# A change to a kernel

A Trainium2 kernel in raw Bass. Each change is traced through the code before it is run; then its result is given, and at the end why.

## The kernel

This version passes the check below. Parts that the changes do not touch are left out, as marked.

~~~python
from contextlib import ExitStack
import numpy as np
import concourse.bass as bass
from concourse import mybir
ALU = mybir.AluOpType
ACT = mybir.ActivationFunctionType
F32 = mybir.dt.float32
F32R = mybir.dt.float32r
I32 = mybir.dt.int32
AX_X = mybir.AxisListType.X
P = 128
T, D = 4096, 256
KD = D // P
H, DH = 8, 32
# ... lines 15 to 25 left out
GK = GQ + PAST
# ... lines 27 to 33 left out
E, HID = 8, 704
TT = T // P
NB = (2 * T + E * (P - 1)) // P
NB_MIN = 2 * T // P
HALF = HID // 2
HCH = -(-HID // P)
HIDP = HCH * P
GU_COLS = KD * 2 * HID
WC = GU_COLS + HCH * D
NRING = 3
HI, LO = 0, 1
PASSES = ((HI, HI), (HI, LO), (LO, HI))
# ... lines 46 to 57 left out
NWARM = 6
# ... lines 59 to 71 left out
NEAR = ((0, 0), (1, 0), (1, 1), (2, 1), (2, 2))
# ... lines 73 to 80 left out
    before = blk[PAST:][None, :] - blk[:, None]
# ... lines 82 to 96 left out
def program(nc, x, pos_t, wq, wk, wv, wpost, wrel, dim_scale, norm_w, router_t, w_raw, alpha, const_d,
            xn_d, bd_d, w_split, out):
    with ExitStack() as ctx:
        cursor = [-(-nc.sbuf_base // 32) * 32]
        def sb(name, shape, dt=F32, at=None):
            n = 4 * int(np.prod(shape[1:]))
            if at is None:
                at = cursor[0]
                cursor[0] += -(-n // 32) * 32
            return nc.alloc_sbuf_tensor_at(name, shape, dt, offset=at)
        def sem(name):
            return ctx.enter_context(nc.semaphore(name))
        psum = ctx.enter_context(nc.psum_tensor("psum", [P, 8, 512], F32))
# ... lines 110 to 132 left out
        ident_m = turns[:, 0:P]
# ... lines 134 to 142 left out
        first_win = sb("first_win", [P, NWIN, D],
                       at=raw_at + (2 * KD * D + -(-(P + (2 + len(NEAR)) * GK) // 8) * 8) * 4)
        xn_all = sb("xn_all", [P, TT, D], at=ring_at)
        xn_m = sb("xn_m", [P, TT, D], F32R, at=ring_at)
        x_all = sb("x_all", [P, TT, D], at=ring_at + 2 * 2 * WC * 4)
        spare_at = cursor[0]
        spare = sb("spare", [P, 15, D])
        def tile8(i):
            return spare[:, i, :].rearrange("p (t e) -> p t e", e=E)
# ... lines 152 to 156 left out
        at, at_m, off = {}, {}, 0
        for name, n in sizes.items():
            at[name] = arena[:, off:off + n]
            at_m[name] = arena_m[:, off:off + n]
            off += n
        win = at["win"].rearrange("p (b d) -> p b d", b=NWIN + 1)
# ... lines 163 to 165 left out
        xw = at["xw"].rearrange("p (b d) -> p b d", b=NXW)
        xnT = at["xnT"].rearrange("p (b k n) -> p b k n", b=2, k=KD)
        qT = at["qT"].rearrange("p (b k n) -> p b k n", b=4, k=KD)
        kT = at["kT"].rearrange("p (b k n) -> p b k n", b=4, k=KD)
        v1 = at["v1"].rearrange("p (b h n) -> p b h n", b=5, h=H)
        bd = at["bd"].rearrange("p (b n h) -> p b n h", b=2, h=H)
        spread = at["rep"].rearrange("p (b h n) -> p b h n", b=2, h=H)
        relT = at["relT"].rearrange("p (b k n) -> p b k n", b=2, k=KD)
        shifted = at["shb"].rearrange("p (b a n h) -> p b a n h", b=2, h=H, a=2)
        ex = at["ex"].rearrange("p (b h n) -> p b h n", b=2, h=H)
        o_sb = at["o"].rearrange("p (h n) -> p h n", h=H)
        res = at["res"].rearrange("p (b d) -> p b d", b=2)
# ... lines 178 to 180 left out
        xT = sb("xT", [P, 2, 2, KD, P], F32R, at=arena_at)
        hT = sb("hT", [P, 2, 2, HCH, P], F32R, at=arena_at + 4 * 4 * KD * P)
        assert 4 * KD * P + 4 * HCH * P <= sum(list(sizes.values())[:list(sizes).index("rep")])
        sg = spare[:, 0:6, :].rearrange("p t n -> p (t n)")[:, 0:2 * HID].rearrange("p (b n) -> p b n", b=2)
        hb = spare[:, 6:12, :].rearrange("p t n -> p (t n)")[:, 0:2 * HIDP].rearrange("p (b n) -> p b n", b=2)
        hb_m = sb("hb_m", [P, 2, HIDP], F32R, at=spare_at + 6 * D * 4)
        y = spare[:, 12:14, :]
        mv = sb("mv", [P, TT, 2])
        mean, var = mv[:, :, 0], mv[:, :, 1]
        st6 = spare[:, 13, 0:TT * 6].rearrange("p (t n) -> p t n", n=6)
        small = sb("small", [P, 8, TT])
        e8 = sb("e8", [P, 8, E])
        e8i = sb("e8i", [P, 3, E], I32)
        sl_i = sb("sl_i", [P, 4, TT], I32)
        al = sb("al", [P, 2])
        be = spare[0:1, 0:3, :].rearrange("p a n -> p (a n)")[:, 0:NB * E].rearrange("p (n e) -> p n e", e=E)
# ... lines 197 to 208 stand in the diff
        s_const = sem("s_const")
        s_turns = sem("s_turns")
        s_tr = sem("s_tr")
        s_dim = sem("s_dim")
        s_small = sem("s_small")
# ... lines 214 to 232 left out
        s_xnst = [sem(f"s_xnst{i}") for i in range(5)]
        s_sst = sem("s_sst")
# ... lines 235 to 240 stand in the diff
        s_inv = sem("s_inv")
        s_tab = sem("s_tab")
# ... lines 243 to 252 left out
        s_rtw = sem("s_rtw")
# ... lines 254 to 289 left out
        s_h = sem("s_h")
        s_ht = sem("s_ht")
        s_hta = sem("s_hta")
        s_htb = sem("s_htb")
        s_htl = sem("s_htl")
        s_dn = sem("s_dn")
        s_y = sem("s_y")
# ... lines 297 to 303 stand in the diff
        XCH = TT // 4
        X0 = XCH // 2
        PARTS = [(0, X0), (X0, XCH)] + [(i * XCH, (i + 1) * XCH) for i in range(1, TT // XCH)]
# ... lines 307 to 312 left out
        def piece(n):
            return E - 1 - n // NPC, slice(n % NPC * PC, (n % NPC + 1) * PC)
        def split_slot(e):
            return e if e < NRING else 1 if e >= E - 2 else e % 2
# ... lines 317 to 321 left out
        NSPL = E * NPC
        CHUNKS = [(0, X0), (X0, XCH), (XCH, 2 * XCH), (2 * XCH, TT)]
        ON_ACT = [t for t in range(TT) if t < X0 or t >= 2 * XCH and t % 4 >= 2]
        ON_POOL = [t for t in range(TT) if t not in ON_ACT]
        S_D = {1: 0, 2: 2, 3: 5}
        def normalised(eng, t):
            if t in ON_ACT:
                eng.wait_ge(s_xn, ON_ACT.index(t) + 1)
            else:
                eng.wait_ge(s_xnd, ON_POOL.index(t) + 1)
        XN_STORED = {3: 7, 4: 9}
        def logit_tiles(s):
            return range(TPS * (s - S_L), TPS * (s - S_L + 1)) if 0 <= s - S_L < TT // TPS else range(0)
# ... lines 335 to 366 left out
        def stage(eng, blocks, b, work):
            if 0 <= b < NB_MIN:
                work(b)
            elif NB_MIN <= b < NB:
                with eng.If(blocks > b):
                    work(b)
        block = ctx.enter_context(nc.Block())
        @block.sync
        def _(sp):
            def load_part(i):
                first, last = PARTS[i]
                sp.dma_start(x_all[:, first:last, :], tile_rows(x, i)).then_inc(s_x[i], 16)
            load_part(0)
            sp.dma_start(turns_raw[:, :], const_d[:, C_ID:C_FIRST + len(NEAR) * GK]).then_inc(s_tr, 16)
            sp.dma_start(vp_raw[:, WV, :, :], wv.rearrange("(k p) e -> p k e", p=P)).then_inc(s_wv, 16)
            for i, w in enumerate((wq, wk)):
                sp.dma_start(att_w[:, i, :, :], w.rearrange("(k p) e -> p k e", p=P)).then_inc(s_attw, 16)
            sp.dma_start(pos_s[:, :, :], pos_t.rearrange("(k p) e -> p k e", p=P)).then_inc(s_rb, 16)
            sp.dma_start(wrel_s, wrel.rearrange("(k p) e -> p k e", p=P)).then_inc(s_rb, 16)
            sp.wait_ge(s_ini, 6)
            for g in range(NWIN):
                for tile, first, row, n in near_rows(g):
# ... lines 389 to 395 stand in the diff
            def rows_stored(done, g):
                for i, (first, last) in enumerate(PARTS):
                    if max(g * GQ - PAST, 0) < last * P and (g + 1) * GQ > first * P:
                        sp.wait_ge(done[i], 16)
            def load_window(g):
                b = window(g)
                if b < NWIN and g >= 2 * NWIN:
                    sp.wait_ge(s_t, g - NWIN + 1)
                    sp.wait_ge(s_xs, g - NWIN + 1)
                if g < NTILE:
                    for tile, first, row, n in near_rows(g):
                        normalised(sp, tile)
                        sp.dma_start(win[row:row + n, b, :], xn_all[first:first + n, tile, :]).then_inc(s_win[b], 16)
                    return
                rows_stored(s_xnst, g)
                sp.dma_start(win[0:PAST + tokens(g), b, :],
                             xn_d[g * GQ - PAST:g * GQ + tokens(g), 0:D]).then_inc(s_win[b], 16)
            def load_x(g):
                if g >= NXW:
                    sp.wait_ge(s_r2, g - NXW + 1)
                sp.dma_start(xw[PAST:PAST + tokens(g), g % NXW, :], x[g * GQ:g * GQ + tokens(g), :]).then_inc(
                    s_xr[g % NXW], 16)
            def flat_out(g):
                sp.wait_ge(s_bde, g + 1)
                sp.dma_start(bd_d[g], bd[0:GQ, g % 2, :, :].rearrange("q n h -> q (n h)")).then_inc(s_bdw[g % 2], 16)
            def shift_in(g):
                b = g % 2
                sp.wait_ge(s_bdw[b], 16 * (g // 2 + 1))
                if g >= 2:
                    sp.wait_ge(s_rep, g - 1)
# ... lines 426 to 429 left out
                sp.dma_start(dst[0:r, 0:half], src[0:NODD, :, half:2 * half]).then_inc(s_band[b], 16)
                sp.dma_start(dst[0:r, half:2 * half], src[0:NODD, :, 0:half]).then_inc(s_band[b], 16)
                sp.dma_start(dst[r:GQ, :], src[NODD:GB]).then_inc(s_band[b], 16)
            def load_expert(e, i):
                sp.wait_ge(s_w, 1 + 16 * ((e - NRING) * LPE + i))
                half, cols = i // NPC, slice(i % NPC * PC, (i % NPC + 1) * PC)
                sp.dma_start(w_ring[:, e % NRING, half, cols].bitcast(F32), w_split[e, :, half, cols]).then_inc(s_w, 16)
            load_x(0)
            load_x(1)
            for s in range(NG + NSTEP):
# ... lines 440 to 447 left out
                if 5 <= s:
                    g = s - 5
                    sp.wait_ge(s_r2, g + 1)
                    sp.dma_start(out[g * GQ:g * GQ + tokens(g), :], res[PAST:PAST + tokens(g), g % 2, :]).then_inc(
# ... lines 452 to 454 left out
            sp.wait_ge(s_tab, 7)
            for i in range(PCS):
                sp.wait_ge(s_wst[i], 16 * split_stores(NSPL + i))
            for e in range(NRING, E):
                done = sp.value_load(first_blk[0:1, e - 2:e - 1], min_val=1, max_val=NB)
                sp.wait_ge(s_dn, done)
                for i in range(LPE):
                    load_expert(e, i)
            sp.wait_ge(s_w, 1 + 16 * (E - NRING) * LPE)
            for i in range(2):
                sp.wait_ge(s_out[i], 16 * stores(NG - 1, i))
        @block.gpsimd
        def _(pool):
# ... lines 468 to 484 left out
            def gather(b):
                if b >= NXG:
                    pool.wait_ge(s_h, b - NXG + 1)
# ... lines 488 to 493 left out
            pool.memset(v1[:, :, :, DH:HV], 1.0).then_inc(s_ini, 1)
# ... lines 495 to 509 left out
            pool.dma_start(x_all[:, PARTS[1][0]:PARTS[1][1], :], tile_rows(x, 1)).then_inc(s_x[1], 16)
            pool.dma_start(const[:, :], const_d[:, 0:NC]).then_inc(s_const, 16)
            pool.wait_ge(s_attw, 32)
            pool.dma_start(x_all[:, PARTS[2][0]:PARTS[2][1], :], tile_rows(x, 2)).then_inc(s_x[2], 16)
# ... lines 514 to 557 left out
            blocks = pool.value_load(in_use[0:1, 0:1], min_val=NB_MIN, max_val=NB)
            for i in range(2):
                pool.wait_ge(s_out[i], 16 * stores(NG - 1, i))
            for b in range(NB):
                stage(pool, blocks, b + NXG, gather)
                stage(pool, blocks, b, scatter)
            total = pool.value_load(in_use[0:1, 1:2], min_val=16 * NB_MIN, max_val=16 * NB)
            pool.wait_ge(s_sc, total)
        @block.scalar
        def _(act):
# ... lines 568 to 576 left out
            def normalise(first, last):
                for t in range(first, last):
                    act.activation(xn_all[:, t, :], x_all[:, t, :], ACT.Identity, bias=small[:, 6, t:t + 1],
                                   scale=small[:, 2, t:t + 1]).then_inc(s_xn, 1)
            def store_xn(i):
                first, last = PARTS[i]
                for t in range(last - 4, last):
                    normalised(act, t)
# ... lines 585 to 589 left out
            def load_raw(n):
                if n < NSPL:
# ... lines 592 to 595 left out
                        act.wait_ge(s_t, NWIN)
                        act.wait_ge(s_xs, NWIN)
# ... lines 598 to 615 stand in the diff
                under = piece_under(n)
                if under is not None:
                    act.wait_ge(s_wst[under % PCS], 16 * split_stores(under + PCS))
                act.wait_ge(s_raw[n % NST], 16 * (n // NST + 1))
                act.activation(w_ring[:, split_slot(e), HI, cols], raw[:, n % NST, :], ACT.Copy).then_inc(s_hi, 1)
            def round_vp(i, loaded):
                act.wait_ge(loaded, 16)
                act.activation(vp_w[:, HI, i, :, :], vp_raw[:, i, :, :], ACT.Copy).then_inc(s_vph, 1)
            def load_part(i):
                first, last = PARTS[i]
                act.dma_start(x_all[:, first:last, :], tile_rows(x, i)).then_inc(s_x[i], 16)
# ... lines 627 to 630 left out
            def round_x(b):
# ... lines 632 to 634 left out
                loaded = act.value_load(blk_load[0:1, b:b + 1], min_val=1, max_val=1 + 16 * LPE * (E - NRING))
                act.wait_ge(s_w, loaded)
                for k in range(KD):
                    ins = act.activation(xT[:, b % 2, HI, k, :], psum[:, x_bank(b), k * P:(k + 1) * P], ACT.Copy,
                                         scale=nwp[:, k:k + 1])
                ins.then_inc(s_xte, 1)
            def evac_x(g):
# ... lines 642 to 645 left out
                act.activation(xv[:, HI, :, :], turned, ACT.Copy)
                act.activation(xnT[:, g % 2, :, :], turned, ACT.Copy).then_inc(s_te, 1)
            def repeat(g):
# ... lines 649 to 653 left out
                act.activation(spread[0:GQ, g % 2, :, 0:CTX],
                               shifted[0:GQ, g % 2, :, :, :].rearrange("p a n h -> p h (a n)"), ACT.Copy).then_inc(s_rep, 1)
# ... lines 656 to 658 left out
            for s in range(NG + NSTEP):
                lt = logit_tiles(s)
# ... lines 661 to 664 left out
                if s == S_R + 1:
                    act.wait_ge(s_ra, 1)
                    act.activation(tile8(2), tile8(1), ACT.Exp).then_inc(s_ea, 1)
# ... lines 668 to 679 left out
                for i in (2, 3):
                    if s == S_D[i] + 1:
# ... lines 682 to 689 stand in the diff
                    act.wait_ge(s_v, s + 1)
                    if s == 0:
# ... lines 692 to 694 left out
                    act.activation(v1[0:GK, s % 5, :, 0:DH], psum[0:GK, 5, 0:D].rearrange("p (h n) -> p h n", h=H),
                                   ACT.Copy).then_inc(s_ve, 1)
                if s + 1 < NG:
                    evac_x(s + 1)
# ... lines 699 to 705 stand in the diff
                        act.wait_ge(s_q0, 1)
                    if s >= 4:
                        act.wait_ge(s_s, s - 3)
                    act.activation(qT[:, s % 4, :, :], psum[:, 0, 0:KD * GQ].rearrange("p (k n) -> p k n", k=KD),
                                   ACT.Copy, scale=q_scale[:, 0:1]).then_inc(s_qe, 1)
# ... lines 711 to 718 stand in the diff
                    if t in ON_ACT:
                        normalise(t, t + 1)
# ... lines 721 to 737 left out
            def silu(b):
                act.wait_ge(s_gt, b + 1)
                if b >= 2:
                    act.wait_ge(s_h, b - 1)
                act.activation(sg[:, b % 2, :].rearrange("p (a n) -> p a n", a=2), psum[:, 0:2, 0:HALF],
                               ACT.Silu, scale=xg[:, b % NXG, D:D + 1]).then_inc(s_sg, 1)
            def round_h(b):
                act.wait_ge(s_ht, b + 1)
                if b >= 2:
                    act.wait_ge(s_dn, b - 1)
                act.activation(hT[:, b % 2, HI, :, :].rearrange("p (a k) n -> p a (k n)", a=2),
                               psum[:, 4:6, 0:3 * P], ACT.Copy).then_inc(s_hta, 1)
            blocks = act.value_load(in_use[0:1, 0:1], min_val=NB_MIN, max_val=NB)
            for b in range(NB + 1):
                if b > 1:
                    stage(act, blocks, b + 1, round_x)
                stage(act, blocks, b, silu)
                if b == 1:
                    stage(act, blocks, b + 1, round_x)
                stage(act, blocks, b - 1, round_h)
        @block.vector
        def _(dve):
            chain = [0]
            def link(ins):
                chain[0] += 1
                ins.then_inc(s_rt, 1)
                dve.wait_ge(s_rt, chain[0])
            def row(i, shape):
# ... lines 766 to 771 stand in the diff
                        if t == part[0]:
                            dve.wait_ge(s_x[n], 16)
                    ins = dve.bn_stats(st6[:, t, :], x_all[:, t, :])
# ... lines 775 to 804 left out
            def positions():
                dve.wait_ge(s_rel, 1)
                for i in range(HC):
                    rows = slice(DH * i, DH * (i + 1))
                    dve.tensor_copy(rel_bd[rows, :, i, :],
                                    psum[rows, 3, 0:KD * NPOS].rearrange("p (k n) -> p k n", k=KD)).then_inc(s_qs, 1)
            def softplus():
# ... lines 812 to 819 left out
                link(dve.tensor_tensor(q_scale[:, 6:7], q_scale[:, 6:7], q_scale[:, 3:4], ALU.mult))
                link(dve.scalar_tensor_tensor(out=q_scale[:, 6:7], in0=q_scale[:, 1:2], scalar=0.0,
# ... lines 822 to 830 stand in the diff
                yield
                dve.wait_ge(s_ea, 3)
                link(dve.tensor_reduce(small[:, 1, :], tile8(2), AX_X, ALU.add))
                link(dve.reciprocal(small[:, 1, :], small[:, 1, :]))
                link(dve.tensor_tensor(tile8(3), tile8(2), row(1, S8), ALU.mult))
                eidx = const[:, C_EXP:C_EXP + E].rearrange("p (a e) -> p a e", a=1).to_broadcast(S8)
                def best(prob, row_of):
                    link(dve.tensor_reduce(small[:, row_of, :], prob, AX_X, ALU.max))
                def first_of(prob, row_of):
                    link(dve.tensor_tensor(tile8(8), prob, row(row_of, S8), ALU.is_equal))
                    link(dve.scalar_tensor_tensor(out=tile8(9), in0=tile8(8), scalar=-float(E), in1=eidx,
                                                  op0=ALU.mult, op1=ALU.add))
                def hot_of(hot):
                    link(dve.tensor_reduce(small[:, 7, :], tile8(9), AX_X, ALU.min))
                    link(dve.tensor_scalar(small[:, 7, :], small[:, 7, :], float(E), None, ALU.add))
                    link(dve.tensor_tensor(hot, eidx, row(7, S8), ALU.is_equal))
                best(tile8(3), 0)
                yield
                first_of(tile8(3), 0)
                hot_of(tile8(10))
                yield
                link(dve.scalar_tensor_tensor(out=tile8(4), in0=tile8(10), scalar=-4.0, in1=tile8(3),
                                              op0=ALU.mult, op1=ALU.add))
                best(tile8(4), 1)
                first_of(tile8(4), 1)
                yield
                hot_of(tile8(11))
                dve.tensor_tensor(tile8(12), tile8(10), tile8(11), ALU.add).then_inc(s_cnt, 1)
# ... lines 859 to 867 left out
                link(dve.tensor_copy(tile8(13), psum[:, 4, TT * E:2 * TT * E].rearrange("p (t e) -> p t e", e=E)))
# ... lines 869 to 880 left out
                dve.tensor_scalar(in_use[:, 0:1], e8i[0:1, 1, E - 1:E], 7, None, ALU.logical_shift_right).then_inc(s_tab, 1)
                dve.tensor_scalar(in_use[:, 1:2], e8i[0:1, 1, E - 1:E], 3, None, ALU.logical_shift_right).then_inc(s_tab, 1)
# ... lines 883 to 933 left out
                dve.wait_ge(s_inv, 2 * TT)
# ... lines 935 to 943 left out
            def hidden(b):
                dve.wait_ge(s_up, b + 1)
                dve.wait_ge(s_sg, b + 1)
                if b >= 2:
                    dve.wait_ge(s_ht, b - 1)
# ... lines 949 to 953 left out
                dve.scalar_tensor_tensor(out=hb[:, b % 2, HID:HIDP], in0=psum[:, 3, HALF - REST:HALF], scalar=scale,
                                         in1=sg[:, b % 2, HID - REST:HID], op0=ALU.mult, op1=ALU.mult).then_inc(s_h, 1)
            def rest_x(b):
                dve.wait_ge(s_xte, b + 1)
                for k in range(KD):
                    ins = dve.scalar_tensor_tensor(out=xT[:, b % 2, LO, k, :], in0=psum[:, x_bank(b), k * P:(k + 1) * P],
                                                   scalar=nwp[:, k:k + 1], in1=xT[:, b % 2, HI, k, :].bitcast(F32),
# ... lines 961 to 966 stand in the diff
                                  xv[:, HI, :, :].bitcast(F32), ALU.subtract).then_inc(s_xvl, 1)
            def turned_biases(g):
                bank, at = turned_at(g)
# ... lines 970 to 972 left out
                dve.tensor_copy(relT[:, g % 2, :, :],
                                psum[:, bank, at:at + KD * GQ].rearrange("p (k n) -> p k n", k=KD)).then_inc(s_rte, 1)
# ... lines 975 to 977 left out
            for s in range(NG + NSTEP):
# ... lines 979 to 982 left out
                if S_R <= s <= S_OH + NBAT:
                    next(route)
                if 0 <= s - 4 < NG:
# ... lines 986 to 988 left out
                    dve.reciprocal(rden[0:GQ, :], pv[:, :, DH:HV].rearrange("p h n -> p (h n)")).then_inc(s_rc, 1)
                    dve.wait_ge(s_rc, g + 1)
                    if g:
                        dve.wait_ge(s_ot, g)
# ... lines 993 to 998 stand in the diff
                    dve.tensor_tensor(ex[0:GK, g % 2, HM:H, :], ex[0:GK, g % 2, HM:H, :],
                                      mask.rearrange("p (a n) -> p a n", a=1).to_broadcast([GK, H - HM, GQ]),
# ... lines 1001 to 1006 left out
                if 0 <= s - 5 < NG:
# ... lines 1008 to 1012 left out
                    dve.tensor_tensor(res[0:GK, g % 2, :], psum[0:GK, 7, 0:D], xw[0:GK, g % NXW, :],
                                      ALU.add).then_inc(s_r2, 1)
                if 0 <= s - 2 < NG - 2 and s not in LATE:
                    turned_biases(s - 2)
                if s + 1 < NG:
                    rest_v(s + 1)
                if s == 1:
                    spread_of(1)
# ... lines 1021 to 1044 left out
                for i in (1, 2, 3):
                    if s == S_D[i]:
# ... lines 1047 to 1053 stand in the diff
                    rest_x(0)
                if s == NG + 2:
# ... lines 1056 to 1058 left out
            def rest_h(b):
                dve.wait_ge(s_hta, b + 1)
# ... lines 1061 to 1064 left out
                dve.tensor_copy(hT[REST:P, b % 2, HI, HCH - 1, :],
                                hT[REST:P, b % 2, LO, HCH - 1, :].bitcast(F32)).then_inc(s_htb, 1)
# ... lines 1067 to 1071 left out
            blocks = dve.value_load(in_use[0:1, 0:1], min_val=NB_MIN, max_val=NB)
            for b in range(1, NB + 2):
                stage(dve, blocks, b + 1, rest_x)
                stage(dve, blocks, b, hidden)
                stage(dve, blocks, b - 1, rest_h)
                stage(dve, blocks, b - 2, weigh)
        @block.tensor
        def _(pe):
            def mm(out_ap, lhs, rhs, first, last):
# ... lines 1081 to 1100 stand in the diff
                mm(psum[:, 4, 0:TT * E], tri, hot, True, True).then_inc(s_cnt, 1)
                mm(psum[:, 4, TT * E:2 * TT * E], ones, hot, True, True).then_inc(s_cnt, 1)
            def tables(j):
                if 0 <= j < NBAT:
                    pe.wait_ge(s_oh, j + 1)
                    for n in range(TB):
                        mm(psum[:, 4, 0:2 * NB], oh[:, j % 2, n, :], ohb[j % 2][:, n, :, :].rearrange("p a n -> p (a n)"),
                           j == 0 and n == 0, j == NBAT - 1 and n == TB - 1).then_inc(s_inv, 1)
            def turn(g):
# ... lines 1110 to 1115 left out
                for k in range(KD):
                    ins = pe.matmul(moved(psum[:, 2, k * GK:(k + 1) * GK]), win_m[0:GK, window(g), k * P:(k + 1) * P], perm_in,
                                    start=True, stop=True, is_transpose=True)
                ins.then_inc(s_t, 1)
            def turn_near(g):
# ... lines 1121 to 1126 left out
                parts = [(i, t) for i, (h, t) in enumerate(NEAR) if h == g]
                for k in range(KD):
                    for i, t in parts:
                        ins = mm(psum[:, 2, k * GK:(k + 1) * GK], xn_all[:, t, k * P:(k + 1) * P], near_in[:, i, :],
                                 t == parts[0][1], t == parts[-1][1])
                ins.then_inc(s_t, 1)
            def turn_x(b):
# ... lines 1134 to 1140 left out
                for k in range(KD):
                    ins = pe.transpose(moved(psum[:, x_bank(b), k * P:(k + 1) * P]), xg_m[:, b % NXG, k * P:(k + 1) * P],
# ... lines 1143 to 1158 stand in the diff
                if b == 0:
                    slots[1] = pe.value_load(blk_slot[0:1, 1:2], min_val=0, max_val=NRING - 1)
                pe.wait_ge(s_xtl, b + 1)
                for j in (0, 1, 2, 3) if b else (2, 3, 0, 1):
                    if b and j == 0:
                        pe.wait_ge(s_sg, b)
                    if b and j == 2:
                        pe.wait_ge(s_h, b)
                    if not b and j == 2:
                        pe.wait_ge(s_ex, NG)
                    if b == 1 and j == 2:
# ... lines 1170 to 1196 stand in the diff
                if b:
                    pe.wait_ge(s_y, b)
                slot = slots[b] if b < NB_MIN else pe.value_load(blk_slot[0:1, b:b + 1], min_val=0, max_val=NRING - 1)
                for c in range(HCH):
                    for ph, pw in PASSES if c < HCH - 1 else PASSES[:2]:
                        first = GU_COLS + c * D
                        w = w_ring[:, bass.ds(slot, 1), pw, first:first + D].rearrange("p s n -> p (s n)")
                        ins = mm(psum[:, 6, 0:D], hT[:, b % 2, ph, c, :], w,
                                 c == 0 and (ph, pw) == PASSES[0], c == HCH - 1 and (ph, pw) == PASSES[1])
                ins.then_inc(s_dn, 1)
            def values(g):
# ... lines 1208 to 1211 left out
                for h in (*range(HM, H), *range(HM)):
# ... lines 1213 to 1215 left out
                    ins = mm(psum[0:GQ, 6, head * HV:(head + 1) * HV], ex[0:GK, g % 2, h, :], v1[0:GK, g % 5, head, :],
                             True, True)
                ins.then_inc(s_pv, 1)
            def project(g):
# ... lines 1220 to 1224 left out
                for k in range(KD):
                    for po, pw in PASSES:
                        ins = mm(psum[0:GK, 7, 0:D], (oT_hi, oT_lo)[po][:, k, :], vp_w[:, pw, WP, k, :],
                                 k == 0 and (po, pw) == PASSES[0], k == KD - 1 and (po, pw) == PASSES[-1])
# ... lines 1229 to 1246 left out
            def turn_biases(g):
                bank, at = turned_at(g)
# ... lines 1249 to 1266 left out
            def queries(s):
# ... lines 1268 to 1272 left out
                for m in range(KD):
                    for k in range(KD):
                        ins = mm(psum[:, 0, m * GQ:(m + 1) * GQ], att_w[:, WQ, k, m * P:(m + 1) * P],
                                 xnT[:, s % 2, k, PAST:GK], k == 0, k == KD - 1)
                ins.then_inc(s_q, 1)
            def keys(s):
# ... lines 1279 to 1283 left out
                for m in range(KD):
                    for k in range(KD):
                        ins = mm(psum[:, 1, m * GK:(m + 1) * GK], att_w[:, WK, k, m * P:(m + 1) * P],
                                 xnT[:, s % 2, k, :], k == 0, k == KD - 1)
                ins.then_inc(s_k, 1)
            def rows_v(s):
# ... lines 1290 to 1293 left out
                for k in range(KD):
                    for px, pw in PASSES:
                        ins = mm(psum[0:GK, 5, 0:D], xv[:, px, k, :], vp_w[:, pw, WV, k, :],
                                 k == 0 and (px, pw) == PASSES[0], k == KD - 1 and (px, pw) == PASSES[-1])
                ins.then_inc(s_v, 1)
            def biases(s):
                pe.wait_ge(s_qe, s + 1)
                pe.wait_ge(s_ve, s + 1)
                for k in range(KD):
# ... lines 1303 to 1311 stand in the diff
                if s == NG + 3:
                    pe.wait_ge(s_spl, NSPL - 1)
# ... lines 1314 to 1319 left out
                if 0 <= s - 3 < NG:
                    scores(s - 3)
# ... lines 1322 to 1331 stand in the diff
                    rows_v(s)
                if s == 0:
                    pe.wait_ge(s_rb, 32)
                    for m in range(KD):
                        for k in range(KD):
                            ins = mm(psum[:, 3, m * NPOS:(m + 1) * NPOS], wrel_s[:, k, m * P:(m + 1) * P], pos_s[:, k, :],
                                     k == 0, k == KD - 1)
                    ins.then_inc(s_rel, 1)
# ... lines 1340 to 1368 stand in the diff
                if s == NG:
                    pe.wait_ge(s_tab, 7)
                    turn_x(0)
                if s == NG + 2:
                    turn_x(1)
            pe.wait_ge(s_spl, NSPL)
# ... lines 1375 to 1382 stand in the diff
    w[:, :, :GU_COLS] = gate_up.reshape(E, 2 * HID, KD, P).transpose(0, 3, 2, 1).reshape(E, P, GU_COLS)
    dn = np.concatenate([down, down[:, :, HID - REST:]], axis=2)
    w[:, :, GU_COLS:] = dn.reshape(E, D, HCH, P).transpose(0, 3, 2, 1).reshape(E, P, HCH * D)
    return w
def kernel(**inputs):
# ... lines 1388 to 1393 left out
    arrays = {
# ... lines 1395 to 1401 left out
        "dim_scale": np.tile(arr("L0_attn_per_dim_scale").reshape(DH, 1), (HC, 1)),
        "norm_w": np.ascontiguousarray(arr("L0_ffn_norm_weight").reshape(1, D)),
        "router_t": turned(arr("L0_ffn_router_weight"), 1, 0),
# ... lines 1405 to 1412 left out
    args.append(nc.dram_tensor("w_split", (E, P, 2, WC), F32, kind="Internal").ap())
# ... lines 1414 to 1417 left out
~~~

## The check

Each version is built for the chip and then run in the instruction-level simulator with its race detector on. The run must end, and the outputs must be finite and agree with the reference within bounds. A version can fail by a data race, a semaphore race, a deadlock, NaN or inf, wrong values, a read of memory that it has not written, or a refusal by the build. The simulator fills memory that was never written with NaN and refuses most reads of bytes that still belong to an earlier tile.

## Change 1, to the kernel above

~~~diff
--- before.py
+++ after.py
@@ -197,12 +197,15 @@
         bef = sb("bef", [1, 4, NB])
         rden = sb("rden", [P, H])
         tab = spare[:, 13, 0:3 * NB].rearrange("p (a n) -> p a n", n=NB)
-        rt_w = sb("rt_w", [P, 2, KD, E])
+        rt_w = sb("rt_w", [P, KD, E])
+        rt_s = sb("rt_s", [P, KD, DH])
         nwp = sb("nwp", [P, KD])
         s_tok = sb("s_tok", [P, TT])
         wrel_s = xg[:, 0:2, 0:D]
         pos_s = xg[:, 2, 0:KD * NPOS].rearrange("p (k n) -> p k n", k=KD)
-        nrmT = spare[:, 8:10, :].rearrange("p a (k n) -> p a k n", k=KD)
+        nrmT = spare[:, 6:10, :].rearrange("p a (k n) -> p a k n", k=KD)
+        lgT = spare[:, 10, 0:P]
+        lgT_m = sb("lgT_m", [P, P], F32R, at=spare_at + 10 * D * 4)
         oh = spare[:, 0:8, :].rearrange("p (b a) n -> p b (a n)", b=2).rearrange("p b (t n) -> p b t n", n=P)
         ohb = [t.rearrange("p a n -> p (a n)")[:, 0:TB * 2 * NB].rearrange("p (t a n) -> p t a n", a=2, n=NB)
                for t in (spare[:, 8:13, :], xg)]
@@ -235,6 +238,9 @@
         s_nt = sem("s_nt")
         s_nte = sem("s_nte")
         s_lg = sem("s_lg")
+        s_lge = sem("s_lge")
+        s_lgt = sem("s_lgt")
+        s_lgc = sem("s_lgc")
         s_ea = sem("s_ea")
         s_cnt = sem("s_cnt")
         s_oh = sem("s_oh")
@@ -297,7 +303,7 @@
         s_sc = sem("s_sc")
         TPS = 4
         S_L = 3
-        S_R = S_L + TT // TPS
+        S_R = S_L + TT // TPS + 1
         S_HOT = S_R + 5
         S_OH = S_R + 15
         NBAT = 2 * TT // TB
@@ -389,7 +395,7 @@
                     normalised(sp, tile)
                     sp.dma_start(first_win[row:row + n, g, :], xn_all[first:first + n, tile, :]).then_inc(s_fwin[g], 16)
             sp.dma_start(vp_raw[:, WP, :, :], wpost.rearrange("(k p) e -> p k e", p=P)).then_inc(s_wp, 16)
-            sp.dma_start(rt_w[:, 0, :, :], router_t.rearrange("(k p) e -> p k e", p=P)).then_inc(s_small, 16)
+            sp.dma_start(rt_w[:, :, :], router_t.rearrange("(k p) e -> p k e", p=P)).then_inc(s_small, 16)
             for k in range(KD):
                 sp.dma_start(nwp[:, k:k + 1], norm_w[:, k * P:(k + 1) * P].rearrange("a p -> p a")).then_inc(s_small, 16)
             sp.dma_start(al[:, 0:1], alpha.to_broadcast([P, 1])).then_inc(s_small, 16)
@@ -598,18 +604,23 @@
                     if n >= NST:
                         act.wait_ge(s_spl, n - NST + 1)
                     act.dma_start(raw[:, n % NST, :], w_raw[e, :, cols]).then_inc(s_raw[n % NST], 16)
-            def normed_evac(t):
-                act.wait_ge(s_nt, t + 1)
-                if t >= 2:
-                    act.wait_ge(s_lg, t - 1)
-                act.activation(nrmT[:, t % 2, :, :], psum[:, 4, D:2 * D].rearrange("p (k n) -> p k n", k=KD),
-                               ACT.Copy).then_inc(s_nte, 1)
+            def turned_rows(u):
+                act.wait_ge(s_nt, u + 1)
+                if u >= 2:
+                    act.wait_ge(s_lg, u // 2)
+                act.activation(nrmT[:, 2 * (u % 2):2 * (u % 2) + 2, :, :].rearrange("p a k n -> p a (k n)"),
+                               psum[:, 4, :].rearrange("p (a n) -> p a n", a=2), ACT.Copy).then_inc(s_nte, 1)
+            def strip_logits(j):
+                act.wait_ge(s_lg, j + 1)
+                if j:
+                    act.wait_ge(s_lgt, j)
+                act.activation(lgT, psum[:, 4, 0:P], ACT.Copy).then_inc(s_lge, 1)
             def round_piece(n):
                 e, cols = piece(n)
                 if split_slot(e) == 0 and split_slot(piece(n - 1)[0]) != 0:
                     for i in range(len(PARTS)):
                         act.wait_ge(s_xnst[i], 16)
-                    act.wait_ge(s_nt, TT)
+                    act.wait_ge(s_nt, TT // 2)
                 if e == 2:
                     for t in range(TT - 4, TT):
                         normalised(act, t)
@@ -682,8 +693,8 @@
                         deviation(i)
                 for n in raw_loads(s):
                     load_raw(n)
-                if lt:
-                    normed_evac(lt[0])
+                if 0 <= s - S_L - 1 < TT // TPS:
+                    strip_logits(s - S_L - 1)
                 if 0 <= s - 2 < NG - 2 and s not in LATE:
                     repeat(s - 2)
                 if s < NG:
@@ -699,7 +710,7 @@
                 if s == 1:
                     deviation(1)
                 if lt:
-                    normed_evac(lt[1])
+                    turned_rows(lt[0] // 2)
                 if s < NG:
                     act.wait_ge(s_q, s + 1)
                     if s == 0:
@@ -711,8 +722,7 @@
                 if s in LATE:
                     repeat(s - 2)
                 if lt:
-                    normed_evac(lt[2])
-                    normed_evac(lt[3])
+                    turned_rows(lt[2] // 2)
                 if s == S_D[3] + 1:
                     act.wait_ge(s_nb, 4)
                 for t in late_tiles(s):
@@ -766,6 +776,7 @@
                 return small[:, i, :].rearrange("p (t a) -> p t a", a=1).to_broadcast(shape)
             S8 = [P, TT, E]
             link(dve.memset(rel_bd[:, :, :, :], 0.0))
+            link(dve.memset(rt_s[:, :, :], 0.0))
             def tile_stats(first, last):
                 for t in range(first, last):
                     for n, part in enumerate(PARTS):
@@ -822,9 +833,9 @@
                                               in1=q_scale[:, 6:7], op0=ALU.max, op1=ALU.add))
                 dve.tensor_scalar(q_scale[:, 0:1], q_scale[:, 6:7], float(Q_SCALE), None, ALU.mult).then_inc(s_q0, 1)
             def routing():
-                dve.wait_ge(s_lg, TT)
+                dve.wait_ge(s_lgc, TT // TPS)
                 dve.wait_ge(s_stok, 1)
-                link(dve.tensor_tensor(tile8(0), psum[:, 4, 0:TT * E].rearrange("p (t e) -> p t e", e=E),
+                link(dve.tensor_tensor(tile8(0), tile8(5),
                                        s_tok[:, :].rearrange("p (t a) -> p t a", a=1).to_broadcast(S8), ALU.mult))
                 link(dve.tensor_reduce(small[:, 0, :], tile8(0), AX_X, ALU.max))
                 dve.tensor_tensor(tile8(1), tile8(0), row(0, S8), ALU.subtract).then_inc(s_ra, 1)
@@ -961,6 +972,10 @@
                                                    op0=ALU.mult, op1=ALU.subtract)
                 ins.then_inc(s_xtl, 1)
             route = routing()
+            def tile_logits(j):
+                dve.wait_ge(s_lgt, j + 1)
+                dve.tensor_copy(tile8(5)[:, TPS * j:TPS * (j + 1), :],
+                                psum[:, 4, P:2 * P].rearrange("p (i n) -> p i n", i=TPS)[:, :, 0:E]).then_inc(s_lgc, 1)
             def rest_v(g):
                 dve.wait_ge(s_te, g + 1)
                 dve.tensor_tensor(xv[:, LO, :, :], psum[:, 2, 0:KD * GK].rearrange("p (k n) -> p k n", k=KD),
@@ -993,6 +1008,8 @@
                     dve.tensor_tensor(o_sb[0:GQ, :, :], pv[:, :, 0:DH],
                                       rden[0:GQ, :].rearrange("p (h n) -> p h n", n=1).to_broadcast([GQ, H, DH]),
                                       ALU.mult).then_inc(s_o, 1)
+                if 0 <= s - S_L - 1 < TT // TPS:
+                    tile_logits(s - S_L - 1)
                 if 0 <= s - 3 < NG:
                     g = s - 3
                     dve.wait_ge(s_ex, g + 1)
@@ -1047,7 +1064,7 @@
                         variance_of(i)
                 if s == 2:
                     dve.wait_ge(s_small, 16 * 4)
-                    dve.tensor_tensor(rt_w[:, 1, :, :], rt_w[:, 0, :, :],
+                    dve.tensor_tensor(rt_s[:, :, 0:E], rt_w[:, :, :],
                                       nwp[:, :].rearrange("p (k a) -> p k a", a=1).to_broadcast([P, KD, E]),
                                       ALU.mult).then_inc(s_rtw, 1)
                 if s == NG:
@@ -1081,20 +1098,32 @@
                 return pe.matmul(out_ap, lhs, rhs, start=first, stop=last)
             def moved(out_ap):
                 return out_ap.bitcast(F32R)
-            def logits(t):
-                if t >= 1:
-                    u = t - 1
-                    pe.wait_ge(s_nte, u + 1)
-                    if u == 0:
-                        pe.wait_ge(s_rtw, 1)
-                    for k in range(KD):
-                        ins = mm(psum[:, 4, u * E:(u + 1) * E], nrmT[:, u % 2, k, :], rt_w[:, 1, k, :], k == 0, k == KD - 1)
-                    ins.then_inc(s_lg, 1)
-                if t < TT:
+            def turn_rows(u):
+                for t in (2 * u, 2 * u + 1):
                     normalised(pe, t)
-                    for k in range(KD):
-                        ins = pe.transpose(moved(psum[:, 4, D + k * P:D + (k + 1) * P]), xn_m[:, t, k * P:(k + 1) * P], ident_m)
-                    ins.then_inc(s_nt, 1)
+                if u:
+                    pe.wait_ge(s_nte, u)
+                if u >= 2:
+                    pe.wait_ge(s_lgc, u // 2)
+                for i in range(2 * KD):
+                    ins = pe.transpose(moved(psum[:, 4, i * P:(i + 1) * P]),
+                                       xn_m[:, 2 * u + i // KD, i % KD * P:(i % KD + 1) * P], ident_m)
+                ins.then_inc(s_nt, 1)
+            def logits(j):
+                pe.wait_ge(s_nte, 2 * (j + 1))
+                if j:
+                    pe.wait_ge(s_lge, j)
+                else:
+                    pe.wait_ge(s_rtw, 1)
+                for k in range(KD):
+                    for i in range(TPS):
+                        ins = mm(psum[DH * i:DH * (i + 1), 4, 0:P], rt_s[:, k, :], nrmT[:, i, k, :], k == 0, k == KD - 1)
+                ins.then_inc(s_lg, 1)
+            def turn_logits(j):
+                pe.wait_ge(s_lge, j + 1)
+                if j:
+                    pe.wait_ge(s_lgc, j)
+                pe.transpose(moved(psum[:, 4, P:2 * P]), lgT_m[:, :], ident_m).then_inc(s_lgt, 1)
             def count():
                 pe.wait_ge(s_cnt, 1)
                 hot = spare[:, 12, :]
@@ -1143,16 +1172,6 @@
                                        ident_m)
                 ins.then_inc(s_xt, 1)
             slots = [None] * NB
-            def hidden_there(b):
-                pe.wait_ge(s_h, b + 1)
-                if b:
-                    pe.wait_ge(s_hta, b)
-                    pe.wait_ge(s_htb, b)
-            def turn_chunk(b, c):
-                ins = pe.transpose(moved(psum[:, 4 + c // 3, (c % 3) * P:(c % 3 + 1) * P]),
-                                   hb_m[:, b % 2, c * P:(c + 1) * P], ident_m)
-                if c == HCH - 1:
-                    ins.then_inc(s_ht, 1)
             def gate_up(b):
                 if b != 1:
                     slots[b] = pe.value_load(blk_slot[0:1, b:b + 1], min_val=0, max_val=NRING - 1)
@@ -1170,27 +1189,26 @@
                         project(NG - 1)
                     if b and j == (1 if b > 1 else 3):
                         stage(pe, blocks, b + 1, turn_x)
-                    between = 1 < b < NB_MIN and j >= 2
-                    if between and j == 2:
-                        hidden_there(b - 1)
                     for k in range(KD):
-                        for i, (px, pw) in enumerate(PASSES):
+                        for px, pw in PASSES:
                             first = (k * 2 * HID) + j * HALF
                             w = w_ring[:, bass.ds(slots[b], 1), pw, first:first + HALF].rearrange("p s n -> p (s n)")
                             ins = mm(psum[:, j, 0:HALF], xT[:, b % 2, px, k, :], w,
                                      k == 0 and (px, pw) == PASSES[0], k == KD - 1 and (px, pw) == PASSES[-1])
-                            n = (j - 2) * KD * len(PASSES) + k * len(PASSES) + i
-                            if between and n % 2:
-                                turn_chunk(b - 1, n // 2)
                     if b and j == 1:
                         ins.then_inc(s_gt, 1)
                     if not b and j == 3:
                         ins.then_inc(s_up, 1)
                 ins.then_inc(s_up if b else s_gt, 1)
             def turn_h(b):
-                hidden_there(b)
+                pe.wait_ge(s_h, b + 1)
+                if b:
+                    pe.wait_ge(s_hta, b)
+                    pe.wait_ge(s_htb, b)
                 for c in range(HCH):
-                    turn_chunk(b, c)
+                    ins = pe.transpose(moved(psum[:, 4 + c // 3, (c % 3) * P:(c % 3 + 1) * P]),
+                                       hb_m[:, b % 2, c * P:(c + 1) * P], ident_m)
+                ins.then_inc(s_ht, 1)
             def down(b):
                 pe.wait_ge(s_hta, b + 1)
                 pe.wait_ge(s_htb, b + 1)
@@ -1303,9 +1321,11 @@
                     ins = mm(psum[0:GQ, 5, D + k * HC * NPOS:D + (k + 1) * HC * NPOS], qT[:, s % 4, k, :],
                              rel_bd[:, k, :, :].rearrange("p h n -> p (h n)"), True, True)
                 ins.then_inc(s_bd, 1)
+            def unread(n):
+                for _ in range(n):
+                    mm(psum[:, 6, 0:D], x_all[:, 0, 0:P], x_all[:, 0, :], True, True)
             pe.wait_ge(s_x[0], 16)
-            for _ in range(NWARM):
-                mm(psum[:, 6, 0:D], x_all[:, 0, 0:P], x_all[:, 0, :], True, True)
+            unread(NWARM)
             turn_near(0)
             pe.wait_ge(s_vpl, 1)
             for s in range(NG + NSTEP):
@@ -1322,10 +1342,8 @@
                 if NG <= s < NG + 2:
                     turn_biases(s - 2)
                 lt = logit_tiles(s)
-                if lt:
-                    logits(lt[0])
-                if s == S_R:
-                    logits(TT)
+                if 0 <= s - S_L - 1 < TT // TPS:
+                    logits(s - S_L - 1)
                 if 0 <= s - 4 < NG:
                     values(s - 4)
                 if s < NG:
@@ -1340,29 +1358,32 @@
                     pe.wait_ge(s_attw, 32)
                 if s == 2:
                     pe.wait_ge(s_turns, 1)
+                if 0 <= s - S_L - 1 < TT // TPS:
+                    turn_logits(s - S_L - 1)
                 if 0 <= s - 5 < NG - 1:
                     project(s - 5)
                 if 0 <= s - 2 < NG - 2 and s not in LATE:
                     turn_biases(s - 2)
+                if s in (2, 3):
+                    unread(2)
                 if s + 1 < NWIN:
                     turn_near(s + 1)
                 elif s + 1 < NG:
                     turn(s + 1)
                 if lt:
-                    logits(lt[1])
+                    turn_rows(lt[0] // 2)
                 if s < NG:
                     queries(s)
-                if lt:
-                    logits(lt[2])
                 if s < NG:
                     keys(s)
                 if lt:
-                    logits(lt[3])
+                    turn_rows(lt[2] // 2)
                 if s == 0:
                     pe.wait_ge(s_qs, 2 + HC)
                 if s < NG:
                     biases(s)
                 if s in LATE:
+                    unread(4)
                     turn_biases(s - 2)
                 if 0 <= s - 4 < NG:
                     turn_out(s - 4)
@@ -1375,8 +1396,7 @@
             blocks = pe.value_load(in_use[0:1, 0:1], min_val=NB_MIN, max_val=NB)
             for b in range(1, NB + 2):
                 stage(pe, blocks, b, gate_up)
-                if not 1 < b < NB_MIN:
-                    stage(pe, blocks, b - 1, turn_h)
+                stage(pe, blocks, b - 1, turn_h)
                 stage(pe, blocks, b - 2, down)
 def weights(gate_up, down):
     w = np.zeros((E, P, WC), gate_up.dtype)
~~~

### Trace

1. Diff in order.
   - `rt_w` shrinks to [P, KD, E]. `rt_s` [P, KD, 32] is new. `nrmT` grows to spare rows 6 to 9. `lgT`/`lgT_m` are two names for 512 bytes of spare row 10.
   - Semaphores `s_lge`, `s_lgt`, `s_lgc` are added. `S_R` goes from 11 to 12, and `S_HOT` and `S_OH` follow.
   - The SP load targets the whole of `rt_w`.
   - ACT: `turned_rows(u)` (two tiles, whole of bank 4) and `strip_logits(j)` replace `normed_evac`; the count in `round_piece` becomes `TT // 2`.
   - DVE: `rt_s` memset, `tile_logits(j)` into `tile8(5)`, routing reads `tile8(5)`, and the norm product goes to `rt_s[:, :, 0:E]`.
   - PE: `turn_rows`, `logits(j)` per four tiles, `turn_logits`; `unread` into bank 6; the transposes of `turn_chunk` leave `gate_up`, and `turn_h` runs for every block.

2. Shapes. `TT` = 32 and `TPS` = 4, so batches are j = 0..7 and pairs u = 0..15. For u = 0 the four transposes fill bank 4 columns 0:512: i = 0,1 are tile 0 with k = 0,1, and i = 2,3 are tile 1. `turned_rows(0)` copies [P, 2, 256] into `nrmT` slots 0,1; u = 1 fills slots 2,3 with tiles 2,3. Slot i therefore holds tile 4j+i, which `nrmT[:, i, k, :]` expects. The last pair, u = 15, puts tiles 30,31 in slots 2,3.

3. Is the column-tiled matmul legal and correctly accumulated? `mm(psum[DH * i:DH * (i + 1), 4, 0:P], rt_s[:, k, :], ...)` has K = 128, M = 32, N = 128. Its outputs start at partitions 0, 32, 64, 96. The Trainium skill's TensorE page lets an output start at exactly these column positions. Four groups are open together in one bank, one per quadrant. The PSUM page clears written-bits per bank and quadrant, so `k == 0` of i = 1 leaves quadrant 0's bits alone. At k = 1 each quadrant adds.

4. Could columns 8..31 of `rt_s` carry NaN? `link(dve.memset(rt_s[:, :, :], 0.0))` writes all 64 columns and is waited on before later DVE work. At s = 2 the product fills columns 0:8 and raises `s_rtw`, for which `logits(0)` waits. Every partition of the strip is then finite.

5. Transposing back. `strip_logits` writes [128, 128] into `lgT`; `turn_logits` turns it into bank 4 columns 128:256, giving row = token and column = 32i+e. `tile_logits` views this as [P, 4, 32], keeps `0:E`, and writes tiles 4j..4j+3. The shape [P, 4, 8] matches on both sides. `lgT_m` starts at `spare_at + 10 * D * 4`, the address of spare row 10.

6. Bank 4 ordering, first trips. At s = 3, `turn_rows(0)` needs no earlier evacuation. `turn_rows(1)` waits `s_nte` 1. At s = 4, `logits(0)` waits `s_nte` 2, so both evacuations have read the bank. `strip_logits(0)` waits `s_lg` 1, `turn_logits(0)` waits `s_lge` 1, and `tile_logits(0)` waits `s_lgt` 1. `turn_rows(2)` waits `s_nte` 2 and `s_lgc` 1. PE, ACT and DVE never touch the bank together.

7. Middle and last trips. At s = 7, `logits(3)` waits `s_nte` 8 and `s_lge` 3; `turn_rows(8)` waits `s_lgc` 4. At s = 10, `turn_rows(14)` and `turn_rows(15)` wait `s_lgc` 7. At s = 11, `logits(7)` waits `s_nte` 16, and `tile_logits(7)` brings `s_lgc` to 8. Routing starts at s = 12 with `wait_ge(s_lgc, TT // TPS)` = 8, which also gives the DVE read of `tile8(5)` its semaphore.

8. SBUF reuse. Is `nrmT` overwritten under PE? `turned_rows(2)` waits `s_lg` 1, raised after all eight matmuls of batch 0; u = 15 waits 7. `lgT` is rewritten for j = 1 only after `s_lgt` 1. Routing overwrites spare rows 8, 9 and 10 after `s_lgc` 8, which follows the last reads of `nrmT` and `lgT`. Any early user of spare rows 5, 6, 7 or 10 in lines left out cannot be checked.

9. Does the order of waits close a cycle at step 4? PE runs `scores(1)`, `logits(0)`, `values(0)`, `rows_v(4)`, `turn_logits(0)`. ACT reaches `strip_logits(0)` before its `s_v` 5 wait. DVE reaches `tile_logits(0)` after the `values(0)` result. The added dependency for DVE is that PE must pass `rows_v(4)`. Its `rest_v(4)` was issued in step 3, and ACT's evacuation for s = 3 also precedes. The remaining waits of `rows_v`, lines 1290 to 1293, are left out. No printed line makes it wait for later DVE work of that step.

10. Second half of a step. PE issues `turn_rows(2j)`, `queries`, `keys`, `turn_rows(2j+1)`, the last waiting `s_nte` 2j+1. ACT calls `turned_rows(2j)` before `act.wait_ge(s_q, s + 1)`, so that count arrives without waiting on the second pair. ACT's second call then follows the query evacuation, and PE has meanwhile issued its transposes. No cycle appears.

11. `round_piece` waits `s_nt` 16. Sixteen calls each add one, and the last is at s = 10, the same step that issued the last old transpose. `xn_all` in ring slot 0 is still protected.

12. Schedule shift. Generator start and end both move by one, so its number of `next` calls is unchanged. `oh` gives `TB` = 8 and `NBAT` = 8, so the last call is at s = 35. `NG` is not printed. PE's `turn_x(0)` waits `s_tab` 7 rather than assuming a step. `next(route)` also precedes `rest_x(0)` within a DVE step.

13. `unread` writes bank 6 columns 0:256 from `x_all` tile 0, already loaded by `s_x[0]`. At s = 2 and 3 `values` has not started, since it begins at s = 4. Could `unread(4)` in a `LATE` step meet DVE's read of `pv` in bank 6? `LATE` and the banks from `turned_at` are left out, so this stays open. Its `x_all` read lies in ring slot 2 (34816 bytes per slot). That slot is overwritten only by expert 2's pieces, after ACT has waited on later `s_q` counts if `LATE` is early.

14. Expert loop. Removing the interleave drops `hidden_there`, but `turn_h` carries the same three waits: `s_h`, `s_hta`, `s_htb`. For b = 2, `gate_up(2)` raises `s_gt` and `s_up`, then `turn_h(1)` waits `s_h` 2, `s_hta` 1 and `s_htb` 1. DVE's `hidden(2)` waits `s_ht` 1, from `turn_h(0)`. ACT's `silu(2)` precedes `round_h(1)`. Every count is available, and `s_ht` still rises once per block.

15. Space grows by 192 bytes per partition (64 + 256 against 128). The full total cannot be formed from the printed lines.

16. Weighing. No printed fault was found. The riskiest new access is the reuse of bank 4 by `turn_rows`, closed by `pe.wait_ge(s_lgc, u // 2)` with `pe.wait_ge(s_nte, u)`. The residual doubt is `unread(4)` in bank 6 and hidden users of spare rows 5 to 7 and 10; either could show as a data race. The forecast is a pass.

Verdict before the run: it passes the check (chance of passing: 78 in 100).

### Result

The version passed the check. It also gave the right result on a Trainium2 chip.

## Why change 1 passed

A near version failed with a data race:

~~~text
PsumBankConflict: PSUM bank conflict (core 0): Activation READ(psum) and the earlier PE WRITE(psum) both use PSUM bank 4, partitions 0-31, and nothing orders them: the earlier instruction is PE instruction #154 and engine Activation is only synchronized with PE instructions through #152.
Prior Instruction I-7142 :  PE Matmult out=[dt.float32r@psum_set+2432:[[4096, 128], [1, 128]]] in=[dt.float32r@turns_62_set:[[368, 128], [1, 128]], dt.float32r@xn_m_70_set+1152:[[8192, 128], [1, 128]]] start_tensor_calc=True stop_tensor_calc=True is_transpose=True tile_size=(128, 128) tile_position=(0, 0) 
[cut]
~~~

From that version to this one (the hunks that bear on the fault; 7 others are left out):

~~~diff
--- before.py
+++ after.py
@@ -1104,8 +1104,9 @@
                 if u:
                     pe.wait_ge(s_nte, u)
-                for i in range(2):
-                    for k in range(KD):
-                        ins = pe.transpose(moved(psum[:, 4 + 3 * i, D + k * P:D + (k + 1) * P]),
-                                           xn_m[:, 2 * u + i, k * P:(k + 1) * P], ident_m)
+                if u >= 2:
+                    pe.wait_ge(s_lgc, u // 2)
+                for i in range(2 * KD):
+                    ins = pe.transpose(moved(psum[:, 4, i * P:(i + 1) * P]),
+                                       xn_m[:, 2 * u + i // KD, i % KD * P:(i % KD + 1) * P], ident_m)
                 ins.then_inc(s_nt, 1)
             def logits(j):
@@ -1344,6 +1345,4 @@
                 if 0 <= s - S_L - 1 < TT // TPS:
                     logits(s - S_L - 1)
-                if lt:
-                    turn_rows(lt[0] // 2)
                 if 0 <= s - 4 < NG:
                     values(s - 4)
@@ -1373,9 +1372,11 @@
                     turn(s + 1)
                 if lt:
-                    turn_rows(lt[2] // 2)
+                    turn_rows(lt[0] // 2)
                 if s < NG:
                     queries(s)
                 if s < NG:
                     keys(s)
+                if lt:
+                    turn_rows(lt[2] // 2)
                 if s == 0:
                     pe.wait_ge(s_qs, 2 + HC)
~~~

The weak point is PSUM bank 4, shared by row transposes, strip logits and the transpose back. In this version `turn_rows(2)` comes after `turn_logits(0)`, whose `pe.wait_ge(s_lge, j + 1)` requires ACT's strip read to be finished. Its own `pe.wait_ge(s_lgc, u // 2)` waits for count 1, so DVE's `tile_logits(0)` read is finished too. `s_nte` 2 covers the two earlier evacuations.

The near version called `turn_rows(lt[0] // 2)` directly after `logits(s - S_L - 1)` and, apart from `normalised(pe, t)` for its input tiles, waited only for `s_nte`. Its message names a PE write at element 2432 = 4 * 512 + 384, so bank 4, columns 384:512. The input offset 1152 = 4 * 256 + 128 is tile 4, k = 1, hence `turn_rows(2)` at s = 4. ACT was synchronized only through PE #152, and the write is #154. The ACT read is not shown in full; it is likely `strip_logits(0)`, reading `psum[:, 4, 0:P]` after `s_lg` 1. Disjoint columns do not help.

The Trainium skill's PSUM page states the deciding rule: two engines may not access one bank and quadrant together, whatever the address. The message applies it to bank 4, partitions 0-31.

The trace in hindsight. The forecast was right. Step 6 decided it: it put `s_lge` 1, `s_lgt` 1 and `s_lgc` 1 before `turn_rows(2)`; step 7 carried the counts to s = 11 correctly.

Step 13 is false where it says slot 2 "is overwritten only by expert 2's pieces": `load_expert` later writes `e % NRING`, and 5 % 3 = 2, so expert 5 goes there too.

Steps 8, 9, 12 and 13 leaned on left-out lines: early users of the spare rows, the waits of `rows_v`, `NG`, and `LATE` with `turned_at`. Step 13's order by "later s_q counts if `LATE` is early" was a guess. The pass settles these doubts for this version, and the build accepted the space of step 15.

To carry over. When several stages on different engines come to share one PSUM bank, check that each PE write into it is ordered after every other engine's last read of the same bank and quadrant, at other columns as well. A wait for the previous evacuation alone does not cover a second reader that is issued after it, such as the strip copy that follows `s_nte` 2.
